# A change to a kernel

A Trainium2 kernel in Tile for eight cores. Each change is traced through the code before it is run; then its result is given, and at the end why.

## The inputs

From the reference program:

~~~python
kernel_name = 'mk_conv_attn_hybrid_d2_conv_nchw256_r2_1ec99b'
~~~

The reference program's inputs, by name, type and shape, before any split over the cores:

~~~text
x: bfloat16 [32, 128, 32, 32]
L0_conv_Wq: bfloat16 [128, 128]
L0_conv_bq: bfloat16 [128]
L0_conv_Wk: bfloat16 [128, 128]
L0_conv_bk: bfloat16 [128]
L0_conv_Wv: bfloat16 [128, 128]
L0_conv_bv: bfloat16 [128]
L1_attn_in_proj_w: bfloat16 [2, 512, 128]
L1_attn_conv_w: bfloat16 [2, 256, 4]
L1_attn_conv_b: bfloat16 [2, 256]
L1_attn_x_proj_w: bfloat16 [2, 48, 256]
L1_attn_dt_proj_w: bfloat16 [2, 256, 16]
L1_attn_dt_proj_b: bfloat16 [2, 256]
L1_attn_A_log: bfloat16 [2, 256, 16]
L1_attn_Dp: bfloat16 [2, 256]
L1_attn_out_proj_w: bfloat16 [2, 128, 256]
L1_attn_ln_g: bfloat16 [128]
L1_attn_ln_b: bfloat16 [128]
L1_attn_w1: bfloat16 [256, 128]
L1_attn_b1: bfloat16 [256]
L1_attn_w2: bfloat16 [128, 256]
L1_attn_b2: bfloat16 [128]
L1_ffn_attention_mask: bfloat16 [8, 1, 1, 2048]
L1_ffn_wr: bfloat16 [128, 1]
L1_ffn_br: bfloat16 [1]
L1_ffn_w1: bfloat16 [128, 512]
L1_ffn_b1: bfloat16 [512]
L1_ffn_w2: bfloat16 [512, 128]
L1_ffn_b2: bfloat16 [128]
~~~

## The kernel

This version passes the check below. Lines that stand in the diff are not repeated here, as marked.

~~~python
import numpy as np
import concourse.bass as bass
from concourse import mybir
from concourse.kernels.custom_comms.mesh import tile_mesh_allgather_device
F32 = mybir.dt.float32
BF = mybir.dt.bfloat16
ALU = mybir.AluOpType
AF = mybir.ActivationFunctionType
AX = mybir.AxisListType
GROUPS = [list(range(8))]
NB = 4
# ... lines 12 to 17 stand in the diff
def kernel(tc, ins, outs):
    nc = tc.nc
    V, S, G, T, SY = nc.vector, nc.scalar, nc.gpsimd, nc.tensor, nc.sync
    PSUM = bass.MemoryType.PSUM
    out = outs[0]
    import contextlib
    with contextlib.ExitStack() as es:
        cp = es.enter_context(tc.tile_pool(name="const", bufs=1))
# ... lines 26 to 37 stand in the diff
            name="tab_mats",
        )
# ... lines 40 to 97 stand in the diff
            while i < len(srcs):
                n = min(8, len(srcs) - i)
                o = o_b()
                for k in range(n):
# ... lines 102 to 184 stand in the diff
            for h in range(2):
# ... lines 186 to 211 stand in the diff
                o = o_f()
# ... lines 213 to 219 stand in the diff
                ET = wp.tile([128, 8, 512], BF, name="ET", tag="et")
                for nq in range(4):
                    nb = nh * 4 + nq
                    oo = []
                    mx2 = wp.tile([128, 2], F32, name="mx2", bufs=2)
                    for h in range(2):
                        o = o_f()
                        T.matmul(o[:], lhsT=q[:, nb * 128:(nb + 1) * 128], rhs=k[:, H[h]], start=True, stop=True)
                        V.reduce_max(mx2[:, h:h + 1], o[:], axis=AX.X)
                        oo.append(o)
                    nm = wp.tile([128, 1], F32, name="nm", bufs=2)
# ... lines 231 to 249 stand in the diff
                    T.matmul(oa[:], lhsT=vT[:, m, :], rhs=ET[:, m, :], start=(m == 0), stop=(m == 7))
                yield
                av = wp.tile([128, 512], F32, name="av", tag="lv")
                V.tensor_tensor(av[:], oa[:], rb[:], op=ALU.mult)
                V.scalar_tensor_tensor(t0[:, H[nh]], av[:], bv[:, 0:1], xb[:, H[nh]], op0=ALU.add, op1=ALU.add)
                yield
            d["t0"] = t0
        def pre(b):
            d = st[b]
            xp = [wp.tile([128, L + 4], BF, name=f"xp{r}", tag=f"s{r}") for r in range(2)]
            for r in range(2):
                V.memset(xp[r][:, 0:4], 0.0)
            def emit(h, c, rs):
                V.tensor_tensor(xp[0][:, 4 + h * 512:4 + (h + 1) * 512], c[:], rs[:], op=ALU.mult)
            yield from layernorm(d["t0"], emit)
            G.tensor_copy(xp[1][:, 4:4 + L], xp[0][:, 4 + L - 1:3:-1])
            d["xc"], d["sz"], d["dt"], d["uT"], d["xd"], d["dg"] = {}, {}, {}, {}, {}, {}
            for r in range(2):
                for t in range(2):
                    i = r * 2 + t
                    xc = bp.tile([128, L], BF, name=f"xc{i}", tag="xc", bufs=RING)
                    sz = bp.tile([128, L], BF, name=f"sz{i}", tag="sz", bufs=RING)
                    d["xc"][i], d["sz"][i] = xc, sz
                    for h in range(2):
                        o = o_f()
# ... lines 275 to 287 stand in the diff
                for h in range(2):
# ... lines 289 to 295 stand in the diff
                o = o_f()
                for j in range(8):
                    for hh in range(2):
                        for t in range(2):
# ... lines 300 to 306 stand in the diff
                    diag = bass.AP(tensor=base.tensor, offset=base.offset, ap=[[8192 + 16, 64], [1024, 8], [1, 16]])
                    SY.dma_start(out=diag, in_=bt[hh * 64:hh * 64 + 64, :, :])
                dg = bp.tile([128, 8, 64, 16], BF, name="dg")
                d["dg"][r] = dg
                SY.dma_start(out=dg[:].rearrange("p j q s -> p (j q s)"), in_=dd[:, :, :].rearrange("p j f -> p (j f)"))
                yield
            for r in range(2):
                for t in range(2):
                    i = r * 2 + t
                    dt = bp.tile([128, L], BF, name=f"dt{i}", tag="dt", bufs=RING)
                    d["dt"][i] = dt
# ... lines 318 to 325 stand in the diff
                    u[:].rearrange("p (j h q) -> p h j q", h=2, j=8),
                    d["dt"][i][:].rearrange("p (h j q) -> p h j q", h=2, j=8),
                    d["xc"][i][:].rearrange("p (h j q) -> p h j q", h=2, j=8),
                    op=ALU.mult,
                )
                o = o_b()
# ... lines 332 to 338 stand in the diff
            d = st[b]
            d["yg"] = {}
            for r in range(2):
                for t in range(2):
                    i = r * 2 + t
                    cd = cdd[(b * 2 + r) % 4]
                    y = py.tile([128, L], F32, name="y")
                    dg, uT = d["dg"][r], d["uT"][i]
                    for s in range(DS):
# ... lines 348 to 355 stand in the diff
                                c0 = h * 512 + j * 64
                                T.matmul(bps[:, c0:c0 + 64], lhsT=uT[h * 64:h * 64 + 64, j, :], rhs=dg[h * 64:h * 64 + 64, j, :, s], start=True, stop=True)
                        hs = wp.tile([128, L], BF, name="hs", bufs=3)
                        V.tensor_tensor_scan(hs[:], a[:], bps[:], 0.0, ALU.mult, ALU.add)
                        hc = wp.tile([128, L], BF, name="hc", bufs=3)
                        G.tensor_tensor(hc[:], hs[:], cb[:, s % 4, :], op=ALU.mult)
                        for h in range(2):
                            T.matmul(y[:, H[h]], lhsT=ident, rhs=hc[:, H[h]], start=(s == 0), stop=False)
                        yield
                    for h in range(2):
                        T.matmul(y[:, H[h]], lhsT=ddp[:, i, :], rhs=d["xc"][i][:, H[h]], start=False, stop=True)
                    yg = wp.tile([128, L], BF, name=f"yg{i}")
                    V.tensor_tensor(yg[:], y[:], d["sz"][i][:], op=ALU.mult)
                    d["yg"][i] = yg
                    yield
        def post(b):
            d = st[b]
            m = wp.tile([128, L], BF, name="m", tag="m")
            for h in range(2):
                o = o_f()
                for i in range(4):
# ... lines 377 to 383 stand in the diff
                V.tensor_tensor(hn[:, H[h]], c[:], rs[:], op=ALU.mult)
            yield from layernorm(m, emit)
            hid = [wp.tile([128, L], BF, name=f"hid{k}", tag=f"s{k + 1}") for k in range(2)]
            for k in range(2):
# ... lines 388 to 394 stand in the diff
                o = o_f()
                T.matmul(o[:], lhsT=identf[:], rhs=d["t0"][:, H[h]], start=True, stop=False)
                T.matmul(o[:], lhsT=ident, rhs=m[:, H[h]], start=False, stop=False)
# ... lines 398 to 404 stand in the diff
            def emit2(h, c, rs):
                V.tensor_tensor(x2f[:, H[h]], c[:], rs[:], op=ALU.mult)
                G.tensor_copy(x2[:, H[h]], x2f[:, H[h]])
            yield from layernorm(t1, emit2)
            o = o_f()
# ... lines 410 to 421 stand in the diff
            for j in range(8):
                V.scalar_tensor_tensor(junk[:], wb[:], wi[:, j:j + 1], negtri[:, 896 - 128 * j:896 - 128 * j + L], op0=ALU.subtract, op1=ALU.is_gt, accum_out=rank[:, j:j + 1])
                yield
            sel = wp.tile([128, 8], F32, name="sel")
            V.tensor_scalar(sel[:], rank[:], KK - 0.5, None, op0=ALU.is_lt)
            sw = wp.tile([128, 8], F32, name="sw")
            V.scalar_tensor_tensor(sw[:], wi[:], br[:, 0:1], sel[:], op0=ALU.add, op1=ALU.mult)
            swb = wp.tile([128, L], BF, name="swb", tag="E", bufs=2)
            swd = wp.tile([128, 8, 128], BF, name="swd", tag="s5")
            for j in range(8):
                V.tensor_scalar(swd[:, j, :], ident, sw[:, j:j + 1], None, op0=ALU.mult)
# ... lines 433 to 439 stand in the diff
            fh = [wp.tile([128, L], BF, name=f"fh{k}", tag=("s1", "s2", "s0", "m")[k]) for k in range(4)]
            for k in range(4):
# ... lines 442 to 449 stand in the diff
                for k in range(4):
                    T.matmul(o[:], lhsT=f2[:, k, :], rhs=fh[k][:, H[h]], start=(k == 0), stop=(k == 3))
                yw = wp.tile([128, 512], BF, name="yw", bufs=2)
                V.scalar_tensor_tensor(yw[:], o[:], fb2[:, 0:1], swb[:, H[h]], op0=ALU.add, op1=ALU.mult)
                V.tensor_tensor(res[:, H[h]], yw[:], base[:, H[h]], op=ALU.add)
                yield
            SY.dma_start(out=gin[b][:, :], in_=res[:])
            tile_mesh_allgather_device(tc, gout[b][:, :, :], gin[b][:, :], replica_groups=GROUPS)
            for r in range(8):
                SY.dma_start(out=out[r * NB + b].rearrange("c h w -> c (h w)"), in_=gout[b][r])
            yield
        def drain(g):
            for _ in g:
                pass
        def side(b):
            if b > 0:
                yield from post(b - 1)
# ... lines 467 to 480 stand in the diff
~~~

## The check

Each version is built for the chip and then run in the instruction-level simulator with its race detector on. The run must end, and the outputs must be finite and agree with the reference within bounds. A version can fail by a data race, a semaphore race, a deadlock, NaN or inf, wrong values, a read of memory that it has not written, or a refusal by the build. The simulator fills memory that was never written with NaN and refuses most reads of bytes that still belong to an earlier tile. Tile gives a tile its slot at its first write; tiles of one tag take their slots in the order in which the code first writes them, while other ready work may be reordered; a deadlock over slots is found when the kernel is built.

## Change 1, to the kernel above

~~~diff
--- before.py
+++ after.py
@@ -12,6 +12,7 @@
 L = 1024
 DS = 16
 KK = 511
+NDG = 2
 RING = 5
 def input_shard_spec():
     return {"x": (("core_a", "core_b", "hbm"), None, None, None)}
@@ -26,12 +27,52 @@
         bp = es.enter_context(tc.tile_pool(name="batch", bufs=2))
         wp = es.enter_context(tc.tile_pool(name="work", bufs=1))
         po = es.enter_context(tc.tile_pool(name="po", bufs=2, space=PSUM))
-        pb = es.enter_context(tc.tile_pool(name="pb", bufs=2, space=PSUM))
-        py = es.enter_context(tc.tile_pool(name="py", bufs=1, space=PSUM))
+        early = tc.tile_pool(name="early", bufs=1, space=PSUM)
+        pe_ = early.__enter__()
+        cur = {"pool": pe_, "tag": "w", "bufs": 2}
+        def use(pool, tag, bufs):
+            cur.update(pool=pool, tag=tag, bufs=bufs)
         def o_f():
-            return po.tile([128, 512], F32, name="o", tag="o")
+            return cur["pool"].tile([128, 512], F32, name="o", tag=cur["tag"], bufs=cur["bufs"])
         def o_b():
-            return po.tile([128, 8, 128], BF, name="ob", tag="o")
+            return cur["pool"].tile([128, 8, 128], BF, name="ob", tag=cur["tag"], bufs=cur["bufs"])
+        NOSYNC = mybir.DependencyInfo(mybir.DependencyClass.NoSync, mybir.DependencyReason.SCHED_ONLY)
+        BASE = "natural_log_exp_and_others"
+        order = {"since": [], "gate": None, "prev": None}
+        def after(inst, name):
+            tc.add_manual_dep(inst.ins, name, NOSYNC, reason="table set order")
+        def act(*a, **k):
+            i = S.activation(*a, **k)
+            if order["gate"] is not None:
+                after(i, order["gate"])
+            order["since"].append(i.ins.name)
+            return i
+        def cpy(dst, src):
+            return act(dst, src, AF.Copy)
+        def burst(*a, **k):
+            i = S.activation(*a, **k)
+            if order["prev"] is None:
+                for n in order["since"]:
+                    after(i, n)
+            else:
+                after(i, order["prev"])
+            order["prev"] = i.ins.name
+            return i
+        def end_burst():
+            p = S.preload_act_table_set(BASE)
+            if order["prev"] is not None:
+                after(p, order["prev"])
+            order.update(since=[], gate=p.ins.name, prev=None)
+        end_burst()
+        def load_x(b):
+            xb = wp.tile([128, L], BF, name="xb")
+            SY.dma_start(out=xb[:], in_=ins["x"][b].rearrange("c h w -> c (h w)"))
+            return xb
+        xb0 = load_x(0)
+        rr = {"n": 0}
+        def dma(out, in_):
+            rr["n"] += 1
+            (SY if rr["n"] % 2 else S).dma_start(out=out, in_=in_)
         eye = np.eye(128, dtype=np.float32)
         tab = nc.inline_tensor(
             np.concatenate([eye, eye - 1.0 / 128.0, np.full((128, 128), 1.0 / 128.0, np.float32), np.ones((128, 128), np.float32)], axis=1),
@@ -40,58 +81,17 @@
         mats = cp.tile([128, 4, 128], BF, name="mats")
         G.dma_start(out=mats[:].rearrange("p a b -> p (a b)"), in_=tab[:, :])
         ident, cent, avg, ones = (mats[:, i, :] for i in range(4))
-        centf = cp.tile([128, 128], F32, name="centf")
-        SY.dma_start(out=centf[:], in_=tab[:, 128:256])
-        identf = cp.tile([128, 128], F32, name="identf")
-        SY.dma_start(out=identf[:], in_=tab[:, 0:128])
-        nt = np.zeros((128, 1024 + 896), np.float32)
-        for p in range(128):
-            nt[p, : 896 + p] = -1e-30
-        ntab = nc.inline_tensor(nt, name="tab_tri")
-        negtri = cp.tile([128, 1920], BF, name="negtri")
-        G.dma_start(out=negtri[:], in_=ntab[:, :])
-        def col(name, ap, k, eng=SY):
+        def col(name, ap, k, eng=None):
             raw = cp.tile([128, k], BF, name=name + "_r")
-            eng.dma_start(out=raw[:], in_=ap)
+            dma(raw[:], ap)
             t = cp.tile([128, k], F32, name=name)
             V.tensor_copy(t[:], raw[:])
             return t
         def colv(name, vec, k):
             return col(name, vec.rearrange("(k p) -> p k", p=128), k)
-        bq = colv("bq", ins["L0_conv_bq"][:], 1)
-        bk = colv("bk", ins["L0_conv_bk"][:], 1)
-        bv = colv("bv", ins["L0_conv_bv"][:], 1)
-        lng = colv("lng", ins["L1_attn_ln_g"][:], 1)
-        b1 = colv("b1", ins["L1_attn_b1"][:], 2)
-        b2 = colv("b2", ins["L1_attn_b2"][:], 1)
-        fb1 = colv("fb1", ins["L1_ffn_b1"][:], 4)
-        fb2 = colv("fb2", ins["L1_ffn_b2"][:], 1)
-        convb = col("convb", ins["L1_attn_conv_b"][:, :].rearrange("r (k p) -> p (r k)", p=128), 4)
-        dtb = col("dtb", ins["L1_attn_dt_proj_b"][:, :].rearrange("r (k p) -> p (r k)", p=128), 4)
-        dpc = col("dpc", ins["L1_attn_Dp"][:, :].rearrange("r (k p) -> p (r k)", p=128), 4)
-        convw = cp.tile([128, 4, 4], F32, name="convw")
-        cwr = cp.tile([128, 4, 4], BF, name="cwr")
-        for r in range(2):
-            SY.dma_start(out=cwr[:, 2 * r:2 * r + 2, :], in_=ins["L1_attn_conv_w"][r].rearrange("(k p) c -> p k c", p=128))
-        V.tensor_copy(convw[:], cwr[:])
-        alog = cp.tile([128, 4, 16], BF, name="alog")
-        for r in range(2):
-            SY.dma_start(out=alog[:, 2 * r:2 * r + 2, :], in_=ins["L1_attn_A_log"][r].rearrange("(k p) c -> p k c", p=128))
-        aneg = cp.tile([128, 4, 16], F32, name="aneg")
-        S.activation(aneg[:], alog[:], AF.Exp)
-        V.tensor_scalar(aneg[:], aneg[:], -1.0, None, op0=ALU.mult)
-        br = cp.tile([128, 1], F32, name="br")
-        brr = cp.tile([128, 1], BF, name="brr")
-        SY.dma_start(out=brr[:], in_=ins["L1_ffn_br"][:].partition_broadcast(128))
-        V.tensor_copy(br[:], brr[:])
-        eps = cp.tile([128, 1], F32, name="eps")
-        V.memset(eps[:], 1e-5)
-        bqs = cp.tile([128, 1], F32, name="bqs")
-        SC = float(128 ** -0.5)
-        V.tensor_scalar(bqs[:], bq[:], SC, None, op0=ALU.mult)
-        def nat(name, ap, shape):
-            t = cp.tile(shape, BF, name=name)
-            SY.dma_start(out=t[:], in_=ap)
+        def nat(name, ap, shape, tag=None):
+            t = wp.tile(shape, BF, name=name, tag=tag) if tag else cp.tile(shape, BF, name=name)
+            dma(t[:], ap)
             return t
         def transposed(dst, srcs, eng=None):
             i = 0
@@ -102,83 +102,129 @@
                     rows = srcs[i + k].shape[0]
                     cols = srcs[i + k].shape[1]
                     T.transpose(o[:cols, k, :rows], srcs[i + k], ident[:rows, :rows])
-                S.copy(dst[:, i:i + n, :], o[:dst.shape[0], :n, :dst.shape[2]])
+                cpy(dst[:, i:i + n, :], o[:dst.shape[0], :n, :dst.shape[2]])
                 i += n
-        wqkv_n = cp.tile([128, 3, 128], BF, name="wqkv_n")
-        for i, k in enumerate(("Wq", "Wk", "Wv")):
-            SY.dma_start(out=wqkv_n[:, i, :], in_=ins["L0_conv_" + k][:, :])
-        wqkv = cp.tile([128, 3, 128], BF, name="wqkv")
-        transposed(wqkv, [wqkv_n[:, i, :] for i in range(3)])
-        inp_n = nat("inp_n", ins["L1_attn_in_proj_w"][:, :, :].rearrange("r (k p) c -> p (r k) c", p=128), [128, 8, 128])
-        cws = cp.tile([128, 16, 128], BF, name="cws")
-        for r in range(2):
-            for t in range(2):
-                for k in range(4):
-                    G.tensor_scalar(cws[:, (r * 2 + t) * 4 + k, :], inp_n[:, r * 4 + t, :], convw[:, r * 2 + t, k:k + 1], None, op0=ALU.mult)
-        cw = cp.tile([128, 16, 128], BF, name="cw")
-        transposed(cw, [cws[:, i, :] for i in range(16)])
-        zw = cp.tile([128, 4, 128], BF, name="zw")
-        transposed(zw, [inp_n[:, r * 4 + 2 + t, :] for r in range(2) for t in range(2)])
-        xp_n = nat("xp_n", ins["L1_attn_x_proj_w"][:, :, :].rearrange("r e d -> e r d"), [48, 2, 256])
-        xpw = cp.tile([128, 4, 48], BF, name="xpw")
-        transposed(xpw, [xp_n[:, r, t * 128:(t + 1) * 128] for r in range(2) for t in range(2)])
-        dt_n = cp.tile([128, 4, 16], BF, name="dt_n")
-        for r in range(2):
-            SY.dma_start(out=dt_n[:, 2 * r:2 * r + 2, :], in_=ins["L1_attn_dt_proj_w"][r].rearrange("(k p) c -> p k c", p=128))
-        dtw = cp.tile([16, 4, 128], BF, name="dtw")
-        transposed(dtw, [dt_n[:, i, :] for i in range(4)])
-        op_n = nat("op_n", ins["L1_attn_out_proj_w"][:, :, :].rearrange("r c d -> c r d"), [128, 2, 256])
-        ow = cp.tile([128, 4, 128], BF, name="ow")
-        transposed(ow, [op_n[:, r, t * 128:(t + 1) * 128] for r in range(2) for t in range(2)])
-        w1_n = nat("w1_n", ins["L1_attn_w1"][:, :].rearrange("(k p) c -> p k c", p=128), [128, 2, 128])
-        w1t = cp.tile([128, 2, 128], BF, name="w1t")
-        transposed(w1t, [w1_n[:, i, :] for i in range(2)])
-        w2_n = nat("w2_n", ins["L1_attn_w2"][:, :], [128, 256])
-        w2t = cp.tile([128, 2, 128], BF, name="w2t")
-        transposed(w2t, [w2_n[:, i * 128:(i + 1) * 128] for i in range(2)])
-        lnb_r = cp.tile([128, 1], BF, name="lnb_r")
-        SY.dma_start(out=lnb_r[:], in_=ins["L1_attn_ln_b"][:].rearrange("(k p) -> p k", p=128))
-        b1f = cp.tile([128, 2], F32, name="b1f")
-        o = o_f()
-        for k in range(2):
-            T.matmul(o[:, k:k + 1], lhsT=w1t[:, k, :], rhs=lnb_r[:], start=True, stop=True)
-        V.tensor_tensor(b1f[:], o[:, 0:2], b1[:], op=ALU.add)
-        w1g = cp.tile([128, 2, 128], BF, name="w1g")
-        V.tensor_scalar(w1g[:], w1t[:], lng[:, 0:1], None, op0=ALU.mult)
-        o = o_f()
-        for k in range(2):
-            T.matmul(o[:, :128], lhsT=w1_n[:, k, :], rhs=w2t[:, k, :], start=(k == 0), stop=(k == 1))
-        wlin = cp.tile([128, 128], BF, name="wlin")
-        V.tensor_scalar(wlin[:], o[:, :128], lng[:, 0:1], 0.01, op0=ALU.mult, op1=ALU.mult)
-        b1h = cp.tile([128, 2], BF, name="b1h")
-        V.tensor_copy(b1h[:], b1f[:])
-        o = o_f()
-        for k in range(2):
-            T.matmul(o[:, 0:1], lhsT=w2t[:, k, :], rhs=b1h[:, k:k + 1], start=(k == 0), stop=(k == 1))
-        b2f = cp.tile([128, 1], F32, name="b2f")
-        V.scalar_tensor_tensor(b2f[:], o[:, 0:1], 0.01, b2[:], op0=ALU.mult, op1=ALU.add)
-        w2s = cp.tile([128, 2, 128], BF, name="w2s")
-        V.tensor_scalar(w2s[:], w2t[:], 0.99, None, op0=ALU.mult)
-        f1 = nat("f1", ins["L1_ffn_w1"][:, :], [128, 512])
-        f2 = nat("f2", ins["L1_ffn_w2"][:, :].rearrange("(k p) c -> p k c", p=128), [128, 4, 128])
-        wr = nat("wr", ins["L1_ffn_wr"][:, :], [128, 1])
-        wrf = cp.tile([128, 1], F32, name="wrf")
-        V.tensor_copy(wrf[:], wr[:])
-        wrb = cp.tile([128, 128], F32, name="wrb")
-        V.tensor_scalar(wrb[:], ones, wrf[:, 0:1], None, op0=ALU.mult)
-        ddp = cp.tile([128, 4, 128], BF, name="ddp")
-        for i in range(4):
-            V.tensor_scalar(ddp[:, i, :], ident, dpc[:, i:i + 1], None, op0=ALU.mult)
-        NDG = 2
-        zt = cp.tile([128, 1024], BF, name="zt")
-        V.memset(zt[:], 0.0)
-        dgd = [nc.dram_tensor(f"dgd{i}", [128, 8, 1024], BF) for i in range(NDG)]
-        for i in range(NDG):
-            for j in range(8):
-                (SY if j % 2 else S).dma_start(out=dgd[i][:, j, :], in_=zt[:])
         cdd = [nc.dram_tensor(f"cdd{i}", [16, 1024], BF) for i in range(4)]
         gin = [nc.dram_tensor(f"gin{i}", [128, 1024], BF) for i in range(NB)]
         gout = [nc.dram_tensor(f"gout{i}", [8, 128, 1024], BF) for i in range(NB)]
+        wqkv_n = wp.tile([128, 3, 128], BF, name="wqkv_n", tag="hs", bufs=3)
+        for i, k in enumerate(("Wq", "Wk", "Wv")):
+            dma(wqkv_n[:, i, :], ins["L0_conv_" + k][:, :])
+        wqkv = cp.tile([128, 3, 128], BF, name="wqkv")
+        transposed(wqkv, [wqkv_n[:, i, :] for i in range(3)])
+        bq = colv("bq", ins["L0_conv_bq"][:], 1)
+        bk = colv("bk", ins["L0_conv_bk"][:], 1)
+        bv = colv("bv", ins["L0_conv_bv"][:], 1)
+        bqs = cp.tile([128, 1], F32, name="bqs")
+        SC = float(128 ** -0.5)
+        V.tensor_scalar(bqs[:], bq[:], SC, None, op0=ALU.mult)
+        eps = cp.tile([128, 1], F32, name="eps")
+        V.memset(eps[:], 1e-5)
+        aneg = b1f = b2f = br = centf = convb = convw = cw = ddp = dgd = dpc = dtb = dtw = f1 = f2 = fb1 = fb2 = identf = lng = negtri = ow = w1g = w2s = wlin = wrb = wrf = xpw = zw = None
+        def prepare():
+            nonlocal aneg, b1f, b2f, br, centf, convb, convw, cw, ddp, dgd, dpc, dtb, dtw, f1, f2, fb1, fb2, identf, lng, negtri, ow, w1g, w2s, wlin, wrb, wrf, xpw, zw
+            centf = cp.tile([128, 128], F32, name="centf")
+            dma(out=centf[:], in_=tab[:, 128:256])
+            identf = cp.tile([128, 128], F32, name="identf")
+            dma(out=identf[:], in_=tab[:, 0:128])
+            convw = cp.tile([128, 4, 4], F32, name="convw")
+            cwr = cp.tile([128, 4, 4], BF, name="cwr")
+            for r in range(2):
+                dma(out=cwr[:, 2 * r:2 * r + 2, :], in_=ins["L1_attn_conv_w"][r].rearrange("(k p) c -> p k c", p=128))
+            V.tensor_copy(convw[:], cwr[:])
+            inp_n = nat("inp_n", ins["L1_attn_in_proj_w"][:, :, :].rearrange("r (k p) c -> p (r k) c", p=128), [128, 8, 128], tag="yg0")
+            cws = wp.tile([128, 16, 128], BF, name="cws", tag="cb", bufs=2)
+            for r in range(2):
+                for t in range(2):
+                    for k in range(4):
+                        G.tensor_scalar(cws[:, (r * 2 + t) * 4 + k, :], inp_n[:, r * 4 + t, :], convw[:, r * 2 + t, k:k + 1], None, op0=ALU.mult)
+            cw = cp.tile([128, 16, 128], BF, name="cw")
+            transposed(cw, [cws[:, i, :] for i in range(16)])
+            zw = cp.tile([128, 4, 128], BF, name="zw")
+            transposed(zw, [inp_n[:, r * 4 + 2 + t, :] for r in range(2) for t in range(2)])
+            xp_n = nat("xp_n", ins["L1_attn_x_proj_w"][:, :, :].rearrange("r e d -> e r d"), [48, 2, 256], tag="yg1")
+            xpw = cp.tile([128, 4, 48], BF, name="xpw")
+            transposed(xpw, [xp_n[:, r, t * 128:(t + 1) * 128] for r in range(2) for t in range(2)])
+            dt_n = wp.tile([128, 4, 16], BF, name="dt_n", tag="res")
+            for r in range(2):
+                dma(out=dt_n[:, 2 * r:2 * r + 2, :], in_=ins["L1_attn_dt_proj_w"][r].rearrange("(k p) c -> p k c", p=128))
+            dtw = cp.tile([16, 4, 128], BF, name="dtw")
+            transposed(dtw, [dt_n[:, i, :] for i in range(4)])
+            yield
+            convb = col("convb", ins["L1_attn_conv_b"][:, :].rearrange("r (k p) -> p (r k)", p=128), 4)
+            dtb = col("dtb", ins["L1_attn_dt_proj_b"][:, :].rearrange("r (k p) -> p (r k)", p=128), 4)
+            dpc = col("dpc", ins["L1_attn_Dp"][:, :].rearrange("r (k p) -> p (r k)", p=128), 4)
+            zt = wp.tile([128, 1024], BF, name="zt", tag="t1")
+            V.memset(zt[:], 0.0)
+            dgd = [nc.dram_tensor(f"dgd{i}", [128, 8, 1024], BF) for i in range(NDG)]
+            for i in range(NDG):
+                SY.dma_start(out=dgd[i][:, :, :], in_=zt[:].unsqueeze(1).to_broadcast([128, 8, 1024]))
+            yield
+            alog = cp.tile([128, 4, 16], BF, name="alog")
+            for r in range(2):
+                dma(out=alog[:, 2 * r:2 * r + 2, :], in_=ins["L1_attn_A_log"][r].rearrange("(k p) c -> p k c", p=128))
+            aneg = cp.tile([128, 4, 16], F32, name="aneg")
+            act(aneg[:], alog[:], AF.Exp)
+            V.tensor_scalar(aneg[:], aneg[:], -1.0, None, op0=ALU.mult)
+            br = cp.tile([128, 1], F32, name="br")
+            brr = cp.tile([128, 1], BF, name="brr")
+            dma(out=brr[:], in_=ins["L1_ffn_br"][:].partition_broadcast(128))
+            V.tensor_copy(br[:], brr[:])
+            yield
+            lng = colv("lng", ins["L1_attn_ln_g"][:], 1)
+            b1 = colv("b1", ins["L1_attn_b1"][:], 2)
+            b2 = colv("b2", ins["L1_attn_b2"][:], 1)
+            fb1 = colv("fb1", ins["L1_ffn_b1"][:], 4)
+            fb2 = colv("fb2", ins["L1_ffn_b2"][:], 1)
+            op_n = nat("op_n", ins["L1_attn_out_proj_w"][:, :, :].rearrange("r c d -> c r d"), [128, 2, 256], tag="yg2")
+            ow = cp.tile([128, 4, 128], BF, name="ow")
+            transposed(ow, [op_n[:, r, t * 128:(t + 1) * 128] for r in range(2) for t in range(2)])
+            w1_n = nat("w1_n", ins["L1_attn_w1"][:, :].rearrange("(k p) c -> p k c", p=128), [128, 2, 128], tag="yg3")
+            w1t = cp.tile([128, 2, 128], BF, name="w1t")
+            transposed(w1t, [w1_n[:, i, :] for i in range(2)])
+            w2_n = nat("w2_n", ins["L1_attn_w2"][:, :], [128, 256], tag="x2")
+            w2t = cp.tile([128, 2, 128], BF, name="w2t")
+            transposed(w2t, [w2_n[:, i * 128:(i + 1) * 128] for i in range(2)])
+            lnb_r = cp.tile([128, 1], BF, name="lnb_r")
+            dma(out=lnb_r[:], in_=ins["L1_attn_ln_b"][:].rearrange("(k p) -> p k", p=128))
+            b1f = cp.tile([128, 2], F32, name="b1f")
+            o = o_f()
+            for k in range(2):
+                T.matmul(o[:, k:k + 1], lhsT=w1t[:, k, :], rhs=lnb_r[:], start=True, stop=True)
+            V.tensor_tensor(b1f[:], o[:, 0:2], b1[:], op=ALU.add)
+            w1g = cp.tile([128, 2, 128], BF, name="w1g")
+            V.tensor_scalar(w1g[:], w1t[:], lng[:, 0:1], None, op0=ALU.mult)
+            o = o_f()
+            for k in range(2):
+                T.matmul(o[:, :128], lhsT=w1_n[:, k, :], rhs=w2t[:, k, :], start=(k == 0), stop=(k == 1))
+            wlin = cp.tile([128, 128], BF, name="wlin")
+            V.tensor_scalar(wlin[:], o[:, :128], lng[:, 0:1], 0.01, op0=ALU.mult, op1=ALU.mult)
+            b1h = cp.tile([128, 2], BF, name="b1h")
+            V.tensor_copy(b1h[:], b1f[:])
+            o = o_f()
+            for k in range(2):
+                T.matmul(o[:, 0:1], lhsT=w2t[:, k, :], rhs=b1h[:, k:k + 1], start=(k == 0), stop=(k == 1))
+            b2f = cp.tile([128, 1], F32, name="b2f")
+            V.scalar_tensor_tensor(b2f[:], o[:, 0:1], 0.01, b2[:], op0=ALU.mult, op1=ALU.add)
+            w2s = cp.tile([128, 2, 128], BF, name="w2s")
+            V.tensor_scalar(w2s[:], w2t[:], 0.99, None, op0=ALU.mult)
+            f1 = nat("f1", ins["L1_ffn_w1"][:, :], [128, 512])
+            f2 = nat("f2", ins["L1_ffn_w2"][:, :].rearrange("(k p) c -> p k c", p=128), [128, 4, 128])
+            wr = nat("wr", ins["L1_ffn_wr"][:, :], [128, 1])
+            wrf = cp.tile([128, 1], F32, name="wrf")
+            V.tensor_copy(wrf[:], wr[:])
+            wrb = cp.tile([128, 128], F32, name="wrb")
+            V.tensor_scalar(wrb[:], ones, wrf[:, 0:1], None, op0=ALU.mult)
+            ddp = cp.tile([128, 4, 128], BF, name="ddp")
+            for i in range(4):
+                V.tensor_scalar(ddp[:, i, :], ident, dpc[:, i:i + 1], None, op0=ALU.mult)
+            nt = np.zeros((128, 1024 + 896), np.float32)
+            for p in range(128):
+                nt[p, : 896 + p] = -1e-30
+            ntab = nc.inline_tensor(nt, name="tab_tri")
+            negtri = cp.tile([128, 1920], BF, name="negtri")
+            G.dma_start(out=negtri[:], in_=ntab[:, :])
+            yield
         H = [slice(0, 512), slice(512, 1024)]
         st = {}
         def layernorm(src, emit):
@@ -186,26 +232,25 @@
                 c = o_f()
                 T.matmul(c[:], lhsT=centf[:] if src.dtype == F32 else cent, rhs=src[:, H[h]], start=True, stop=True)
                 sq = wp.tile([128, 512], BF, name="sq")
-                S.activation(sq[:], c[:], AF.Square)
+                act(sq[:], c[:], AF.Square)
                 v = o_f()
                 T.matmul(v[:], lhsT=avg, rhs=sq[:], start=True, stop=True)
                 lv = wp.tile([128, 512], F32, name="lv")
-                S.activation(lv[:], v[:], AF.Ln, bias=eps[:, 0:1])
+                act(lv[:], v[:], AF.Ln, bias=eps[:, 0:1])
                 rs = wp.tile([128, 512], F32, name="rstd")
-                S.activation(rs[:], lv[:], AF.Exp, scale=-0.5)
+                act(rs[:], lv[:], AF.Exp, scale=-0.5)
                 emit(h, c, rs)
                 yield
         def attn(b):
             d = st[b] = {}
-            xb = wp.tile([128, L], BF, name="xb")
-            SY.dma_start(out=xb[:], in_=ins["x"][b].rearrange("c h w -> c (h w)"))
+            xb = xb0 if b == 0 else load_x(b)
             q = wp.tile([128, L], BF, name="q", tag="s0")
             k = wp.tile([128, L], BF, name="k", tag="s1")
             for i, (dst, bias, sc) in enumerate(((q, bqs, SC), (k, bk, 1.0))):
                 for h in range(2):
                     o = o_f()
                     T.matmul(o[:], lhsT=wqkv[:, i, :], rhs=xb[:, H[h]], start=True, stop=True)
-                    S.activation(dst[:, H[h]], o[:], AF.Identity, bias=bias[:, 0:1], scale=sc)
+                    act(dst[:, H[h]], o[:], AF.Identity, bias=bias[:, 0:1], scale=sc)
                     yield
             vT = wp.tile([128, 8, 128], BF, name="vT", tag="s2")
             for h in range(2):
@@ -213,7 +258,7 @@
                 for j in range(4):
                     m = h * 4 + j
                     T.matmul(o[:, j * 128:(j + 1) * 128], lhsT=xb[:, m * 128:(m + 1) * 128], rhs=wqkv[:, 2, :], start=True, stop=True)
-                S.copy(vT[:, h * 4:h * 4 + 4, :], o[:].rearrange("p (a c) -> p a c", a=4))
+                cpy(vT[:, h * 4:h * 4 + 4, :], o[:].rearrange("p (a c) -> p a c", a=4))
                 yield
             t0 = bp.tile([128, L], F32, name="t0")
             for nh in range(2):
@@ -231,19 +276,19 @@
                     V.tensor_reduce(nm[:], mx2[:], op=ALU.max, axis=AX.X, negate=True)
                     E = wp.tile([128, L], BF, name="E", tag="E", bufs=2)
                     for h in range(2):
-                        S.activation(E[:, H[h]], oo[h][:], AF.Exp, bias=nm[:, 0:1])
+                        act(E[:, H[h]], oo[h][:], AF.Exp, bias=nm[:, 0:1])
                     yield
                     pT = o_b()
                     for m in range(8):
                         T.transpose(pT[:, m, :], E[:, m * 128:(m + 1) * 128], ident)
-                    S.copy(ET[:, :, nq * 128:(nq + 1) * 128], pT[:])
+                    cpy(ET[:, :, nq * 128:(nq + 1) * 128], pT[:])
                     yield
                 ob = o_f()
                 for m in range(8):
                     T.matmul(ob[:], lhsT=ones, rhs=ET[:, m, :], start=(m == 0), stop=(m == 7))
                 rb = wp.tile([128, 512], F32, name="rb", tag="rstd")
-                S.activation(rb[:], ob[:], AF.Ln)
-                S.activation(rb[:], rb[:], AF.Exp, scale=-1.0)
+                act(rb[:], ob[:], AF.Ln)
+                act(rb[:], rb[:], AF.Exp, scale=-1.0)
                 yield
                 oa = o_f()
                 for m in range(8):
@@ -275,13 +320,13 @@
                         for k in range(4):
                             s0 = 1 + k + h * 512
                             T.matmul(o[:], lhsT=cw[:, i * 4 + k, :], rhs=xp[r][:, s0:s0 + 512], start=(k == 0), stop=(k == 3))
-                        S.activation(xc[:, H[h]], o[:], AF.Silu, bias=convb[:, i:i + 1])
-                        yield
+                        burst(xc[:, H[h]], o[:], AF.Silu, bias=convb[:, i:i + 1])
                     for h in range(2):
                         o = o_f()
                         T.matmul(o[:], lhsT=zw[:, i, :], rhs=xp[r][:, 4 + h * 512:4 + (h + 1) * 512], start=True, stop=True)
-                        S.activation(sz[:, H[h]], o[:], AF.Silu)
-                        yield
+                        burst(sz[:, H[h]], o[:], AF.Silu)
+                end_burst()
+                yield
             for r in range(2):
                 xd = wp.tile([48, L], BF, name="xd", bufs=2)
                 d["xd"][r] = xd
@@ -289,7 +334,7 @@
                     o = o_f()
                     for t in range(2):
                         T.matmul(o[:48, :], lhsT=xpw[:, r * 2 + t, :], rhs=d["xc"][r * 2 + t][:, H[h]], start=(t == 0), stop=(t == 1))
-                    S.copy(xd[:, H[h]], o[:48, :])
+                    cpy(xd[:, H[h]], o[:48, :])
                     yield
                 cd = cdd[(b * 2 + r) % 4]
                 SY.dma_start(out=cd[:, :], in_=xd[32:48, :])
@@ -300,7 +345,7 @@
                             c0 = hh * 512 + j * 64
                             T.matmul(o[hh * 64:hh * 64 + 64, j * 16:(j + 1) * 16], lhsT=d["xc"][r * 2 + t][:, c0:c0 + 64], rhs=xpw[:, r * 2 + t, 16:32], start=(t == 0), stop=(t == 1))
                 bt = wp.tile([128, 8, 16], BF, name="bt", bufs=2)
-                S.copy(bt[:], o[:, :128].rearrange("p (j s) -> p j s", j=8))
+                cpy(bt[:], o[:, :128].rearrange("p (j s) -> p j s", j=8))
                 dd = dgd[(b * 2 + r) % NDG]
                 for hh in range(2):
                     base = dd[hh * 64:hh * 64 + 64, :, 0:16]
@@ -318,8 +363,9 @@
                     for h in range(2):
                         o = o_f()
                         T.matmul(o[:], lhsT=dtw[:, i, :], rhs=d["xd"][r][:16, H[h]], start=True, stop=True)
-                        S.activation(dt[:, H[h]], o[:], AF.Softplus, bias=dtb[:, i:i + 1])
-                        yield
+                        burst(dt[:, H[h]], o[:], AF.Softplus, bias=dtb[:, i:i + 1])
+            end_burst()
+            yield
             for i in range(4):
                 u = wp.tile([128, L], BF, name="u", tag="s5")
                 V.tensor_tensor(
@@ -332,7 +378,7 @@
                 for j in range(8):
                     T.transpose(o[:, j, :], u[:, j * 128:(j + 1) * 128], ident)
                 uT = bp.tile([128, 8, 128], BF, name=f"uT{i}", tag="uT", bufs=RING)
-                S.copy(uT[:], o[:])
+                cpy(uT[:], o[:])
                 d["uT"][i] = uT
                 yield
         def scans(b):
@@ -348,8 +394,8 @@
                         if s % 4 == 0:
                             cb = wp.tile([128, 4, L], BF, name="cb", bufs=2)
                             SY.dma_start(out=cb[:], in_=cd[s:s + 4, :].partition_broadcast(128))
-                        a = wp.tile([128, L], F32, name="a", bufs=2)
-                        S.activation(a[:], d["dt"][i][:], AF.Exp, scale=aneg[:, i, s:s + 1])
+                        a = wp.tile([128, L], F32, name="a", bufs=4)
+                        act(a[:], d["dt"][i][:], AF.Exp, scale=aneg[:, i, s:s + 1])
                         bps = pb.tile([128, L], F32, name="bps")
                         for j in range(8):
                             for h in range(2):
@@ -377,7 +423,7 @@
                     yg = d["yg"][i]
                     rhs = yg[:, H[h]]
                     T.matmul(o[:], lhsT=ow[:, i, :], rhs=rhs, start=(i == 0), stop=(i == 3))
-                S.copy(m[:, H[h]], o[:])
+                cpy(m[:, H[h]], o[:])
                 yield
             hn = wp.tile([128, L], BF, name="hn", tag="s0")
             def emit(h, c, rs):
@@ -388,7 +434,7 @@
                 for h in range(2):
                     o = o_f()
                     T.matmul(o[:], lhsT=w1g[:, k, :], rhs=hn[:, H[h]], start=True, stop=True)
-                    S.activation(hid[k][:, H[h]], o[:], AF.Relu, bias=b1f[:, k:k + 1])
+                    act(hid[k][:, H[h]], o[:], AF.Relu, bias=b1f[:, k:k + 1])
                     yield
             t1 = wp.tile([128, L], F32, name="t1")
             for h in range(2):
@@ -398,7 +444,7 @@
                 T.matmul(o[:], lhsT=wlin[:], rhs=hn[:, H[h]], start=False, stop=False)
                 for k in range(2):
                     T.matmul(o[:], lhsT=w2s[:, k, :], rhs=hid[k][:, H[h]], start=False, stop=(k == 1))
-                S.activation(t1[:, H[h]], o[:], AF.Identity, bias=b2f[:, 0:1])
+                act(t1[:, H[h]], o[:], AF.Identity, bias=b2f[:, 0:1])
                 yield
             x2 = wp.tile([128, L], BF, name="x2")
             x2f = wp.tile([128, L], F32, name="x2f")
@@ -410,12 +456,12 @@
             for j in range(8):
                 T.matmul(o[:, j:j + 1], lhsT=x2f[:, j * 128:(j + 1) * 128], rhs=wrf[:], start=True, stop=True)
             wi = wp.tile([128, 8], F32, name="wi")
-            S.copy(wi[:], o[:, :8])
+            cpy(wi[:], o[:, :8])
             wb = wp.tile([128, L], F32, name="wb", tag="et")
             for h in range(2):
                 o = o_f()
                 T.matmul(o[:], lhsT=wrb[:], rhs=x2f[:, H[h]], start=True, stop=True)
-                S.copy(wb[:, H[h]], o[:])
+                cpy(wb[:, H[h]], o[:])
                 yield
             rank = wp.tile([128, 8], F32, name="rank")
             junk = wp.tile([128, L], BF, name="junk", tag="E", bufs=2)
@@ -433,7 +479,7 @@
             for h in range(2):
                 o = o_f()
                 T.matmul(o[:], lhsT=ones, rhs=swd[:, h * 4:h * 4 + 4, :].rearrange("p a c -> p (a c)"), start=True, stop=True)
-                S.copy(swb[:, H[h]], o[:])
+                cpy(swb[:, H[h]], o[:])
                 yield
             base = wp.tile([128, L], BF, name="base", tag="s3")
             G.tensor_tensor(base[:], t1[:], x2f[:], op=ALU.add)
@@ -442,8 +488,9 @@
                 for h in range(2):
                     o = o_f()
                     T.matmul(o[:], lhsT=f1[:, k * 128:(k + 1) * 128], rhs=x2[:, H[h]], start=True, stop=True)
-                    S.activation(fh[k][:, H[h]], o[:], AF.Gelu_apprx_tanh, bias=fb1[:, k:k + 1])
-                    yield
+                    burst(fh[k][:, H[h]], o[:], AF.Gelu_apprx_tanh, bias=fb1[:, k:k + 1])
+            end_burst()
+            yield
             res = wp.tile([128, L], BF, name="res")
             for h in range(2):
                 o = o_f()
@@ -467,14 +514,30 @@
             if b + 1 < NB:
                 yield from attn(b + 1)
                 yield from pre(b + 1)
-        drain(attn(0))
-        drain(pre(0))
+        def step(g, *where):
+            use(*where)
+            return next(g, "end") != "end"
+        EO, EW, PO = (pe_, "eo", 4), (pe_, "w", 2), (po, "o", 2)
+        prep, a0 = prepare(), attn(0)
+        while step(a0, *EO):
+            step(prep, *EW)
+        while step(prep, *EW):
+            pass
+        p0 = pre(0)
+        while step(p0, *EO):
+            pass
+        early.__exit__(None, None, None)
+        pb = es.enter_context(tc.tile_pool(name="pb", bufs=2, space=PSUM, reuse_waits="tile"))
+        py = es.enter_context(tc.tile_pool(name="py", bufs=1, space=PSUM, reuse_waits="tile"))
+        use(*PO)
+        RATE = 1.4
         for b in range(NB):
             sd = side(b)
-            alive = True
-            for n, _ in enumerate(scans(b)):
-                for _k in range(2):
-                    if alive and next(sd, "end") == "end":
-                        alive = False
+            alive, credit = True, 0.0
+            for _ in scans(b):
+                credit += RATE
+                while alive and credit >= 1.0:
+                    credit -= 1.0
+                    alive = step(sd, *PO)
             drain(sd)
         drain(post(NB - 1))
~~~

### Trace

1. Hunks in order.
 - `NDG = 2` moves to module level; `RING = 5` is untouched.
 - PSUM: pools `pb` and `py` leave the start. A pool `early` with tags `eo` (4) and `w` (2) comes in, and `o_f`/`o_b` allocate from `cur`.
 - New `act`, `burst`, `end_burst` add NoSync edges on ScalarE; `preload_act_table_set` is called; `dma` alternates SY and S.
 - Setup moves to the generator `prepare()`. Staging tiles move from `cp` to `wp` tags (`hs`, `yg0`..`yg3`, `cb`, `res`, `t1`, `x2`). The zeroing of `dgd` becomes one broadcast DMA per tensor.
 - `layernorm`, `attn`, `scans` and `post` call `act`/`cpy`. Silu, Softplus and Gelu call `burst`, with the yields inside those loops removed. `a` goes from 2 to 4 slots.
 - Driver: `prepare` and `attn(0)` interleave, `early` closes, `pb`/`py` open, and the side generator runs at 1.4 steps per scan step.

2. PSUM banks. Does the early phase fit? `o` has 2 slots in `po`, `eo` 4 and `w` 2, each of 2 KiB: at most 8 banks. Afterwards `po` is 2, `pb` is 2 × 4 KiB = 4 banks and `py` is 2 banks: 8. The limit is 8 banks per partition, so both phases fit. `early.__exit__` stands before `pb` is created.

3. Which slot tag does a suspended generator use? `step` calls `use(*where)` before each `next`, so an `o_f()` inside the step sees its own tag. `oa` is held across a yield in `attn`, but on `eo`, while `prepare` allocates on `w`. In the main loop only the side generator uses `po`; scans use `pb` and `py`. This closes.

4. SBUF. `a` adds 2 × 4 KiB = 8192 bytes. Leaving `cp`: `wqkv_n` 768, `inp_n` 2048, `cws` 4096, `xp_n` 1024, `dt_n` 128, `op_n` 1024, `w1_n` 512, `w2_n` 512, `zt` 2048, together 12160. Each borrowed tag has a later tile at least as large (`cb` 8192 against `cws` 4096, `t1` 4096 against `zt` 2048). Use falls.

5. Names. The `nonlocal` list has `centf`, `cw`, `zw`, `xpw`, `dtw`, `convb`, `dtb`, `dgd`, `aneg`, `ddp`, `negtri`, `wrf`, `wrb`, `f1`, `f2` and the rest that `pre`, `scans` and `post` read. `while step(prep, *EW): pass` finishes them before `p0 = pre(0)` runs. `attn(0)` reads only `wqkv`, `bqs`, `bk`, `bv`, `ident`, `ones`, all set before. The `dgd` source `to_broadcast([128, 8, 1024])` repeats only on the read side, which the Trainium skill allows on its DMA page.

6. The ScalarE edges. `burst` puts its first instruction after every name in `order["since"]`, and later ones after `order["prev"]`. `end_burst` puts the preload after `prev` and makes it the gate. Every later `act` has `after(i, order["gate"])`. So each `act` traced after a burst must follow the whole burst. All edges point backwards in program order, so alone they form no cycle. Question: does anything in a burst wait for an instruction that the code writes later? Slot waits can do that.

7. Slots of tag `xc`. `xc = bp.tile(..., tag="xc", bufs=RING)` with `RING = 5`, four tiles per batch. Batch 0 takes slots 0..3. Batch 1: `xc0` takes slot 4, `xc1` slot 0 (after batch 0's `xc0`), `xc2` slot 1 (after batch 0's `xc1`), `xc3` slot 2 (after batch 0's `xc2`). The last scan reader of batch 0's tile i is `T.matmul(y[:, H[h]], lhsT=ddp[:, i, :], rhs=d["xc"][i][:, H[h]], start=False, stop=True)`, after all 16 states of that i.

8. Scan step count. Each i yields 16 times in the `s` loop and once after `yg`: 17, so 68 in all. The final read of tile i=0 is traced by yield 17, i=1 by yield 34, i=2 by yield 51.

9. Side step count for b = 0. There is no `post`. `attn(1)`: Q and K yield 4, `vT` 2; each `nh` yields 4 × 2 for `nq`, then 3 (after `rb`, after `oa`, after `t0`) = 11, so 22. Total 28. `pre(1)` begins in call 29: `layernorm` yields at calls 29 and 30. Call 31 runs all of r=0 (tiles 0 and 1: 8 Silu bursts, then `end_burst()`); call 32 runs r=1 (tiles 2 and 3).

10. When those calls occur. With `RATE = 1.4`, after 22 scan yields credit has totalled 30.8: 30 calls, 0.8 left. After yield 23 it is 2.2, so calls 31 and 32 both run there. At yield 23 the scan is at i=1, with s=0..5 traced.

11. Call 31: `xc1` of batch 1 needs batch 0's `xc0`, whose reads ended in code by yield 17. `xc0` has the spare slot. The `sz` ring behaves alike, since `yg` for i=0 is also traced by yield 17. No forward wait.

12. Call 32: the burst that first writes batch 1's `xc2` needs slot 1, held by batch 0's `xc1` until the `ddp` matmul of i=1. That matmul is traced after yield 33. It closes the accumulation in `y`, which first needs states s=6..15, and each of these needs `act(a[:], d["dt"][i][:], AF.Exp, ...)` through `hs` and `hc`.

13. Those Exp calls are traced after call 32's `end_burst()`, so the first of them, s=6, carries an edge to its preload. The preload follows the last `sz` burst, which follows through `prev` the `xc2` burst. The ring is: `xc2` burst → slot of batch 0's `xc1` → `ddp` matmul → s=6 Exp → preload → `xc2` burst. Could the four `a` slots let the later Exps run early? No, the gate binds the Exp itself. Could reordering break it? No edge of the ring is optional.

14. Why the old code escaped: plain `S.activation` calls had no gate, so scan Exps could be placed ahead of the blocked Silus. Rate 2 met the same slot wait without a ring. `xc3` of batch 1 is worse still, waiting on i=2, whose reads end by yield 51.

15. Remaining places. During `pre(0)` the ring has five slots for four tiles, so the early bursts do not block. The Softplus burst covers all four `dt` tiles of one batch at once, under the same ring of five, and has the same hazard. How `reuse_waits="tile"` acts is not shown; the finding does not need it.

16. Weighing: space, names and PSUM close. The slot wait against the table-set gate is a cycle on every schedule, in the first side pass at scan yield 23. Tile finds a deadlock over slots when the kernel is built, ahead of any simulated value. The forecast is a deadlock.

Verdict before the run: it deadlocks (chance of passing: 5 in 100).

### Result

The version deadlocked.

~~~text
concourse.bass_interp.DeadlockException: Deadlock detected!
Tile cb_2098 (needed by I-2099, InstDMACopy from kernel.py::396) is waiting for a slot of tag 'cb' (without tag= or offset=, a tile's tag is its name) of pool 'work' (bufs=2); all of that tag's slots are held by cb_1660, cb_1865.
Tile bps_1869 (needed by I-1870, InstMatmult from kernel.py::403) is waiting for a slot of tag 'bps' (without tag= or offset=, a tile's tag is its name) of pool 'pb' (bufs=2); all of that tag's slots are held by bps_1808, bps_1838.
Tile xb_6186 (needed by I-6187, InstDMACopy from kernel.py::69) is waiting for a slot of tag 'xb' (without tag= or offset=, a tile's tag is its name) of pool 'work' (bufs=1); all of that tag's slots are held by xb_3788.
Tile xc2_1765 (needed by I-1772, InstActivation from kernel.py::53) is waiting for a slot of tag 'xc' of pool 'batch' (bufs=5); all of that tag's slots are held by xc0_1724, xc1_1744, xc1_625, xc2_646, xc3_666.
Tile o_1779 (needed by I-1780, InstMatmult from kernel.py::326) is waiting for a slot of tag 'o' (without tag= or offset=, a tile's tag is its name) of pool 'po' (bufs=2); all of that tag's slots are held by o_1767, o_1773.
If the tiles on a line above must be live at the same time, raise bufs= for their tag or give some of them another tag.
Core 0, ins I-1778, InstActivation from kernel.py::53 deadlocked waiting for instruction I-1772, InstActivation from kernel.py::53 to start in instruction I-1778
Core 0, ins I-1781, InstActivation from kernel.py::53 deadlocked waiting for instruction I-1780, InstMatmult from kernel.py::326 to complete in instruction I-1781
Core 0, ins I-1781, InstActivation from kernel.py::53 deadlocked waiting for instruction I-1778, InstActivation from kernel.py::53 to start in instruction I-1781
Core 0, ins I-1783, InstMatmult from kernel.py::326 deadlocked waiting for instruction I-1780, InstMatmult from kernel.py::326 to start in instruction I-1783
[cut]
~~~

## Trying a fix

Steps 7, 12 and 13 found this fault. The message shows `xc2_1765` for I-1772 waiting behind `xc1_625`, `xc2_646` and `xc3_666`, and I-1778 waiting for I-1772. The repair makes `pre` wait for the old tiles' readers. `RING = 7` would add 16384 bytes, against 3968 freed.

~~~diff
--- before.py
+++ after.py
@@ -311,4 +311,6 @@
             d["xc"], d["sz"], d["dt"], d["uT"], d["xd"], d["dg"] = {}, {}, {}, {}, {}, {}
             for r in range(2):
+                while b > 0 and len(st[b - 1]["yg"]) < 2 * r + 1:
+                    yield
                 for t in range(2):
                     i = r * 2 + t
~~~

For `r = 1`, the Silu burst is now traced after `yg` of i=2, so `xc3` and `sz3` meet finished readers. The later `dt` and `uT` writes, which also need tiles 0 to 2 of the old batch, are covered too. No space is added. The wait ends because `drain(sd)` follows all scans. The second `dg` still waits forward, but no gated activation needs it. A fault in the PSUM handover through `reuse_waits` could have been hidden. Chance of passing: 77 in 100.

The patched version passed the check.

The run confirms that waiting for batch `b - 1`'s readers removes the deadlock; it was not run on a chip. The patch cures the fault for the check and keeps `RING = 5` and the gates. Its price is that batch 1's r=1 bursts move from scan yield 23 to 51, and steps spent waiting do no work. The try's words on the second `dg` were too wide: later gated calls, such as the copies of `m` in `post(1)`, do need it through the scans. What matters is that no `burst` in `pre(1)` needs it, so its wait for batch 0's i=3 closes no ring. The r=0 hold never binds at `RATE = 1.4`, so no run tested it. The byte counts hold, but no run showed that a larger ring would not fit.

## Why change 1 failed

The rule comes from the code: every `act` traced after an `end_burst()`, up to the next one, carries an edge to that preload, so nothing inside a burst may need a result that those later calls produce. In the earlier kernel, plain `S.activation` calls carried no gate, so later Exps could go ahead of a Silu that waited for a slot.

On a chip. The build stops while the instructions are being ordered, so no program exists and nothing reaches a chip.

The trace in hindsight. Step 13 decided it, on the counts of steps 7 to 12, which a recount confirms: 28 calls for `attn(1)`, two for `layernorm`, and calls 31 and 32 at yield 23 (32.2 credits).

One slip, in step 5: "`attn(0)` reads only `wqkv`, `bqs`, `bk`, `bv`, `ident`, `ones`" leaves out `xb0` and `SC`, both also set before; its closure stands.

Step 15's second hazard, the Softplus burst, is real in the code: call 39 comes at yield 28, and batch 1's `dt2` needs the slot of batch 0's i=1, whose s=11..15 Exps come later. The patched version lacks it, since the `dt` writes are traced after the r=1 hold. It also passed with `reuse_waits="tile"` in place, which the first version never got to run.

To carry over. When a change adds ordering edges that hold later instructions behind a group, list the slots that group must acquire and count whether each one's last reader depends on an instruction traced after the gate.
